# Causal attention layer: input tiles preloaded into the residual buffer, key scratch re-laid so one load fills a head's stack, longer score lead and reordered sync-queue loads

A Trainium2 kernel in raw Bass, reviewed for correctness before it was run.

## The reference

~~~python
import numpy as np
import jax
import jax.numpy as jnp
def _softmax(x, axis=-1):
    return jax.nn.softmax(x, axis=axis)
def _gelu(x):
    return jax.nn.gelu(x, approximate=True)
def _silu(x):
    return jax.nn.silu(x)
def _sigmoid(x):
    return jax.nn.sigmoid(x)
def _layernorm(x, axis=-1, eps=1e-05):
    m = jnp.mean(x, axis=axis, keepdims=True)
    v = jnp.var(x, axis=axis, keepdims=True)
    return (x - m) / jnp.sqrt(v + eps)
def _scatter_add(tgt, idx, src, axis=0):
    return tgt.at[idx].add(src)
def _segment_sum(src, seg, n):
    return jax.ops.segment_sum(src, seg, n)
kernel_name = 'mk_seq_postln_d2_jaxref_r8_15b184'
def setup_inputs(seed: int=0):
    np.random.seed(seed)
    _w = jnp.asarray
    def _L0_attn_setup():
        import jax, jax.numpy as jnp
        import numpy as np
        B, T, D, H = (1, 512, 128, 16)
        DK = D // H
        SCALE = 1.0 / float(np.sqrt(DK))
        NEG = -1000000000.0
        key = jax.random.key(seed)
        k1, k2, k3 = jax.random.split(key, 3)
        x = jax.random.normal(k1, (B, T, D), dtype=jnp.float32)
        Wqkv = jax.random.normal(k2, (3 * D, D), dtype=jnp.float32) * 0.02
        Wout = jax.random.normal(k3, (D, D), dtype=jnp.float32) * 0.02
        return {'x': x, 'Wqkv': Wqkv, 'Wout': Wout}
    _L0_attn_in = _L0_attn_setup()
    def _L0_ffn_setup():
        import jax, jax.numpy as jnp
        import numpy as np
        B, S, D, F, E, K = (2, 256, 128, 256, 8, 2)
        key = jax.random.key(seed)
        ks = jax.random.split(key, 5)
        scale = 0.02
        return {'x': jax.random.normal(ks[0], (B, S, D), dtype=jnp.float32), 'Wg': jax.random.normal(ks[1], (E, D), dtype=jnp.float32) * scale, 'W1': jax.random.normal(ks[2], (E, F, D), dtype=jnp.float32) * scale, 'W2': jax.random.normal(ks[3], (E, F, D), dtype=jnp.float32) * scale, 'W3': jax.random.normal(ks[4], (E, D, F), dtype=jnp.float32) * scale}
    _L0_ffn_in = _L0_ffn_setup()
    def _L1_attn_setup():
        import jax, jax.numpy as jnp
        import numpy as np
        DIM = 128
        NUM_HEADS = 16
        HEAD_DIM = DIM // NUM_HEADS
        def _rope_tables(seq_len, dim, dtype):
            inv_freq = 1.0 / 10000.0 ** (jnp.arange(0, dim, 2, dtype=jnp.float32) / dim)
            t = jnp.arange(seq_len, dtype=jnp.float32)
            freqs = jnp.outer(t, inv_freq)
            return (jnp.cos(freqs).astype(dtype), jnp.sin(freqs).astype(dtype))
        def _apply_rope(x, cos_emb, sin_emb):
            x1 = x[..., 0::2]
            x2 = x[..., 1::2]
            return jnp.concatenate((x1 * cos_emb - x2 * sin_emb, x1 * sin_emb + x2 * cos_emb), axis=-1)
        key = jax.random.key(seed)
        k_x, k_qkv, k_out, k_b = jax.random.split(key, 4)
        B, S, D = (2, 256, DIM)
        x = jax.random.normal(k_x, (B, S, D), dtype=jnp.float32)
        w_qkv = jax.random.normal(k_qkv, (3 * D, D), dtype=jnp.float32) * (1.0 / np.sqrt(D))
        w_out = jax.random.normal(k_out, (D, D), dtype=jnp.float32) * (1.0 / np.sqrt(D))
        b_out = jax.random.normal(k_b, (D,), dtype=jnp.float32) * 0.01
        return {'x': x, 'w_qkv': w_qkv, 'w_out': w_out, 'b_out': b_out}
    _L1_attn_in = _L1_attn_setup()
    def _L1_ffn_setup():
        import jax, jax.numpy as jnp
        import numpy as np
        key = jax.random.key(seed)
        ks = jax.random.split(key, 6)
        B, L, D, E = (4, 256, 128, 4)
        H = 4 * D
        x = jax.random.normal(ks[0], (B, L, D), dtype=jnp.float32)
        rW1 = jax.random.normal(ks[1], (D, 2 * D), dtype=jnp.float32) * (2.0 / D) ** 0.5
        rb1 = jnp.zeros((2 * D,), dtype=jnp.float32)
        rW2 = jax.random.normal(ks[2], (2 * D, E), dtype=jnp.float32) * (2.0 / (2 * D)) ** 0.5
        rb2 = jnp.zeros((E,), dtype=jnp.float32)
        We1 = jax.random.normal(ks[3], (E, D, H), dtype=jnp.float32) * (2.0 / D) ** 0.5
        be1 = jnp.zeros((E, H), dtype=jnp.float32)
        We2 = jax.random.normal(ks[4], (E, H, D), dtype=jnp.float32) * (2.0 / H) ** 0.5
        be2 = jnp.zeros((E, D), dtype=jnp.float32)
        return {'x': x, 'rW1': rW1, 'rb1': rb1, 'rW2': rW2, 'rb2': rb2, 'We1': We1, 'be1': be1, 'We2': We2, 'be2': be2}
    _L1_ffn_in = _L1_ffn_setup()
    _d = {'L0_attn_x': _L0_attn_in['x'], 'L0_attn_Wqkv': _L0_attn_in['Wqkv'], 'L0_attn_Wout': _L0_attn_in['Wout'], 'L0_ffn_Wg': _L0_ffn_in['Wg'], 'L0_ffn_W1': _L0_ffn_in['W1'], 'L0_ffn_W2': _L0_ffn_in['W2'], 'L0_ffn_W3': _L0_ffn_in['W3'], 'L1_attn_w_qkv': _L1_attn_in['w_qkv'], 'L1_attn_w_out': _L1_attn_in['w_out'], 'L1_attn_b_out': _L1_attn_in['b_out'], 'L1_ffn_rW1': _L1_ffn_in['rW1'], 'L1_ffn_rb1': _L1_ffn_in['rb1'], 'L1_ffn_rW2': _L1_ffn_in['rW2'], 'L1_ffn_rb2': _L1_ffn_in['rb2'], 'L1_ffn_We1': _L1_ffn_in['We1'], 'L1_ffn_be1': _L1_ffn_in['be1'], 'L1_ffn_We2': _L1_ffn_in['We2'], 'L1_ffn_be2': _L1_ffn_in['be2']}
    _x0 = _d['L0_attn_x']
    _d['L0_attn_x'] = jax.random.normal(jax.random.fold_in(jax.random.key(seed), 1), (4, 1024, 128), dtype=_x0.dtype)
    del _x0
    return _d
def reference(L0_attn_x, L0_attn_Wqkv, L0_attn_Wout, L0_ffn_Wg, L0_ffn_W1, L0_ffn_W2, L0_ffn_W3, L1_attn_w_qkv, L1_attn_w_out, L1_attn_b_out, L1_ffn_rW1, L1_ffn_rb1, L1_ffn_rW2, L1_ffn_rb2, L1_ffn_We1, L1_ffn_be1, L1_ffn_We2, L1_ffn_be2):
    def _L0_attn_ref(x, Wqkv, Wout):
        import jax, jax.numpy as jnp
        import numpy as np
        B, T, D, H = (1, 512, 128, 16)
        DK = D // H
        SCALE = 1.0 / float(np.sqrt(DK))
        NEG = -1000000000.0
        b, t, d = x.shape
        qkv = jnp.einsum('btd,ed->bte', x, Wqkv)
        qkv = qkv.reshape(b, t, 3, H, DK).transpose(2, 0, 3, 1, 4)
        q, k, v = (qkv[0], qkv[1], qkv[2])
        scores = jnp.einsum('bhtd,bhsd->bhts', q, k) * SCALE
        scores = jnp.clip(scores, -10.0, 10.0)
        mask = jnp.triu(jnp.full((t, t), NEG, dtype=scores.dtype), k=1)
        scores = scores + mask[None, None, :, :]
        attn = jax.nn.softmax(scores, axis=-1)
        out = jnp.einsum('bhts,bhsd->bhtd', attn, v)
        out = out.transpose(0, 2, 1, 3).reshape(b, t, d)
        return jnp.einsum('btd,ed->bte', out, Wout)
    def _L0_ffn_ref(x, Wg, W1, W2, W3):
        import jax, jax.numpy as jnp
        import numpy as np
        B, S, D, F, E, K = (2, 256, 128, 256, 8, 2)
        k = K
        scores = jnp.einsum('bsd,ed->bse', x, Wg)
        topk_scores, topk_idx = jax.lax.top_k(scores, k)
        topk_probs = jax.nn.softmax(topk_scores, axis=-1)
        h1 = jnp.einsum('bsd,efd->bsef', x, W1)
        h2 = jnp.einsum('bsd,efd->bsef', x, W2)
        hidden = jax.nn.silu(h1) * h2
        expert_out = jnp.einsum('bsef,edf->bsed', hidden, W3)
        onehot = jax.nn.one_hot(topk_idx, scores.shape[-1], dtype=x.dtype)
        gating = jnp.einsum('bsk,bske->bse', topk_probs, onehot)
        return jnp.einsum('bse,bsed->bsd', gating, expert_out)
    def _L1_attn_ref(x, w_qkv, w_out, b_out):
        import jax, jax.numpy as jnp
        import numpy as np
        DIM = 128
        NUM_HEADS = 16
        HEAD_DIM = DIM // NUM_HEADS
        def _rope_tables(seq_len, dim, dtype):
            inv_freq = 1.0 / 10000.0 ** (jnp.arange(0, dim, 2, dtype=jnp.float32) / dim)
            t = jnp.arange(seq_len, dtype=jnp.float32)
            freqs = jnp.outer(t, inv_freq)
            return (jnp.cos(freqs).astype(dtype), jnp.sin(freqs).astype(dtype))
        def _apply_rope(x, cos_emb, sin_emb):
            x1 = x[..., 0::2]
            x2 = x[..., 1::2]
            return jnp.concatenate((x1 * cos_emb - x2 * sin_emb, x1 * sin_emb + x2 * cos_emb), axis=-1)
        B, S, D = x.shape
        H, hd = (NUM_HEADS, HEAD_DIM)
        qkv = jnp.einsum('bsd,ed->bse', x, w_qkv)
        q, k, v = jnp.split(qkv, 3, axis=-1)
        q, k, v = (t.reshape(B, S, H, hd).transpose(0, 2, 1, 3) for t in (q, k, v))
        cos_emb, sin_emb = _rope_tables(S, hd, x.dtype)
        q = _apply_rope(q, cos_emb, sin_emb)
        k = _apply_rope(k, cos_emb, sin_emb)
        scores = jnp.einsum('bhqd,bhkd->bhqk', q, k) / jnp.sqrt(jnp.asarray(hd, x.dtype))
        attn = jax.nn.softmax(scores, axis=-1)
        out = jnp.einsum('bhqk,bhkd->bhqd', attn, v)
        out = out.transpose(0, 2, 1, 3).reshape(B, S, D)
        return jnp.einsum('bsd,ed->bse', out, w_out) + b_out
    def _L1_ffn_ref(x, rW1, rb1, rW2, rb2, We1, be1, We2, be2):
        import jax, jax.numpy as jnp
        import numpy as np
        E = We1.shape[0]
        top_k = min(2, E)
        rh = jax.nn.gelu(x @ rW1 + rb1, approximate=False)
        router_logits = rh @ rW2 + rb2
        router_probs = jax.nn.softmax(router_logits, axis=-1)
        expert_weights, expert_indices = jax.lax.top_k(router_probs, top_k)
        one_hot = jax.nn.one_hot(expert_indices, E, dtype=x.dtype)
        token_mask = one_hot.sum(axis=2)
        combine_w = (one_hot * expert_weights[..., None]).sum(axis=2)
        out = jnp.zeros_like(x)
        for e in range(E):
            xi = x * token_mask[..., e:e + 1]
            h = jax.nn.gelu(xi @ We1[e] + be1[e], approximate=False)
            yo = h @ We2[e] + be2[e]
            out = out + yo * combine_w[..., e:e + 1]
        return out
    x = L0_attn_x
    x = _layernorm(x + _L0_attn_ref(x, L0_attn_Wqkv, L0_attn_Wout), axis=-1)
    x = _layernorm(x + _L0_ffn_ref(x, L0_ffn_Wg, L0_ffn_W1, L0_ffn_W2, L0_ffn_W3), axis=-1)
    x = _layernorm(x + _L1_attn_ref(x, L1_attn_w_qkv, L1_attn_w_out, L1_attn_b_out), axis=-1)
    x = _layernorm(x + _L1_ffn_ref(x, L1_ffn_rW1, L1_ffn_rb1, L1_ffn_rW2, L1_ffn_rb2, L1_ffn_We1, L1_ffn_be1, L1_ffn_We2, L1_ffn_be2), axis=-1)
    return x
_drawn_inputs = setup_inputs
def setup_inputs(seed=0):
    import zlib
    import numpy as np
    out = dict(_drawn_inputs(seed))
    spreads = {'L1_ffn_rb1': (0.0, 0.1),
     'L1_ffn_rb2': (0.0, 0.1),
     'L1_ffn_be1': (0.0, 0.1),
     'L1_ffn_be2': (0.0, 0.1)}
    factors = {'L0_attn_Wqkv': 2.831, 'L0_attn_Wout': 3.474, 'L0_ffn_Wg': 2.697, 'L0_ffn_W1': 2.708}
    for name, (base, spread) in spreads.items():
        noise = np.random.default_rng([zlib.crc32(name.encode()), seed]).standard_normal(out[name].shape)
        drawn = base * np.exp(spread * noise) if base else spread * noise
        out[name] = jnp.asarray(drawn.astype(out[name].dtype))
    for name, factor in factors.items():
        out[name] = (out[name] * factor).astype(out[name].dtype)
    return out
~~~

## The kernel before

This version passed the check below.

Parts that the change does not touch are left out, as marked.

~~~python
from contextlib import ExitStack
import numpy as np
import concourse.bass as bass
from concourse import mybir
ALU = mybir.AluOpType
ACT = mybir.ActivationFunctionType
AXX = mybir.AxisListType.X
F32 = mybir.dt.float32
F32R = mybir.dt.float32r
U32 = mybir.dt.uint32
P = 128
B, T, D, H = 4, 1024, 128, 16
DK = D // H
NTOK = B * T
CH = 512
TPC = CH // P
CPB = T // CH
KT = T // P
NT = NTOK // P
HG = 4
G = H // HG
NG = B * G
SLOT = 32
E0, F0 = 8, 256
E1, F1 = 4, 512
NH = E0 * F0 // P
assert NH == E1 * F1 // P
SCALE = float(DK) ** -0.5
CLIP = 10.0
EPS = 1e-5
NS = 2
NP = 4
AHEAD = 2
CP = 6
PAIRS = KT * HG
PAIRS_STEP = 2
SB = 3
PAIR_HEADS = (2, 0, 3, 1)
ROWS = 2 * SLOT
class Causal:
    HEADS = (0, 2, 1, 3)
    LEAD = 3
    NORM_PREV, DIVIDE_PREV, SAVE_PREV = 2, 4, 0
    SAVE_0, NORM_0, DIVIDE_0 = 4, 6, 8
    def __init__(self, sem):
        self.n = 0
        pieces = []
        for qc in range(CPB):
            d = qc * TPC
            for kt in range(d):
                pieces += [("full", [(qc, kt, j, 0, CH)]) for j in self.HEADS]
            pieces += [("first", [(qc, d, j, 0, CH)]) for j in self.HEADS]
            pieces += [("edges", [(qc, d + 3, j, 0, P), (qc, d + 1, j, P, 3 * P)]) for j in self.HEADS]
            pieces += [("twins", [(qc, d + 2, j, 0, 2 * P), (qc, d + 2, j + 1, 2 * P, 2 * P)]) for j in (0, 2)]
        self.slots = [pieces[k:k + 3] for k in range(0, len(pieces), 3)]
        self.N = len(self.slots)
        assert len(pieces) == 3 * self.N and self.N % 2 == 0 and self.N % CP == 0
        self.last_kt = [qc * TPC + 2 for qc in range(CPB)]
        self.where, ends = {}, {}
# ... lines 60 to 65 left out
        self.blocks_at = [sorted((b for b in ends if ends[b] == n), key=lambda b: (b[0], last[b]))
                          for n in range(self.N)]
        self.V = len(ends)
        self.first_chunk = sum(b[0] == 0 for b in ends)
        self.clips = []
        for slot in self.slots:
            runs = []
            for bk, (kind, _) in enumerate(slot):
                if runs and runs[-1][0] == kind:
                    runs[-1][2] += 1
                else:
                    runs.append([kind, bk, 1])
            self.clips.append(runs)
        self.loads = 4 * HG
        self.stacks_loaded = [sem(f"l0_stacks_loaded{p}") for p in range(2)]
        self.zeroed = sem("l0_zeroed")
        self.v_staged = sem("l0_v_staged")
        self.scores_ready = sem("l0_scores_ready")
        self.exp_done = sem("l0_exp_done")
        self.clip_done = sem("l0_clip_done")
        self.pv_done = sem("l0_pv_done")
        self.o_saved = sem("l0_o_saved")
        self.spare_ready = sem("l0_spare_ready")
        self.spare_free = sem("l0_spare_free")
        self.chain = sem("l0_chain")
        self.normed = sem("l0_normed")
    def order_of(self, n):
        out = []
        for k in range(2):
            for bk, (_, parts) in enumerate(self.slots[n]):
                for qc, kt, j, off, w in parts[k:k + 1]:
                    out.append((bk, j, kt, (qc + 1) * CH - w, w, off))
        return out
    def read_by(self, n):
        k = n if n >= 0 else n + self.N
        return sum(len(b) for b in self.blocks_at[:k + 2]) - (0 if n >= 0 else self.V)
    def values_before(self, i):
        return self.V * i
class Full:
    FIRST = PAIRS - 2 * PAIRS_STEP
    TURN_STEPS = (9, 1)
# ... lines 107 to 149 left out
class Chain:
    def __init__(self, eng, sem):
        self.eng, self.sem, self.base, self.n = eng, sem, 0, 0
    def at(self, base):
        self.base, self.n = base, 0
    def link(self, ins, apart=None):
# ... lines 156 to 160 left out
def build_program(nc, d, out):
    with ExitStack() as ctx:
        def sb(name, shape, dt=F32):
            return ctx.enter_context(nc.sbuf_tensor(name, shape, dt))
        def sem(name):
            return ctx.enter_context(nc.semaphore(name))
        with ExitStack() as overlay:
            bank = [overlay.enter_context(nc.psum_tensor(f"bank{i}", [P, CH], F32)) for i in range(4)]
            pair = [overlay.enter_context(nc.psum_tensor(f"hid_pair{i}", [P, 2, CH], F32)) for i in range(2)]
            hbank = [pair[0][:, 0, :], pair[0][:, 1, :], pair[1][:, 0, :], pair[1][:, 1, :]]
        with ExitStack() as overlay:
            causal_o = overlay.enter_context(nc.psum_tensor("causal_o", [P, CH], F32))
            spare = overlay.enter_context(nc.psum_tensor("spare", [P, CH], F32))
            triple = [overlay.enter_context(nc.psum_tensor(f"triple{i}", [P, 3, CH], F32)) for i in range(2)]
        with ExitStack() as overlay:
            sbank = [overlay.enter_context(nc.psum_tensor(f"score{i}", [P, CH], F32)) for i in range(SB)]
            full_o = overlay.enter_context(nc.psum_tensor("full_o", [P, CH], F32))
            ring = [overlay.enter_context(nc.psum_tensor(f"max_pair{i}", [P, 2, CH], F32)) for i in range(2)]
# ... lines 179 to 210 left out
        with ExitStack() as overlay:
            def osb(name, shape, dt=F32):
                return overlay.enter_context(nc.sbuf_tensor(name, shape, dt))
# ... lines 214 to 222 left out
            with ExitStack() as layer_only:
                cprobs = [layer_only.enter_context(nc.sbuf_tensor(f"cprobs{k}", [P, 3, CH], F32)) for k in range(CP)]
            with ExitStack() as layer_only:
                probs = [layer_only.enter_context(nc.sbuf_tensor(f"probs{k}", [P, HG, CH], F32)) for k in range(NP)]
        with ExitStack() as overlay:
# ... lines 228 to 241 left out
            gate_t = osb("gate_t", [2 * E0, CH], F32R)
            xs = [osb(f"xs{i}", [P, TPC, D]) for i in range(2)]
            xt = [osb(f"xt{i}", [P, CH]) for i in range(2)]
            xt2 = xt[1]
            qk_hi = [osb(f"qk_hi{i}", [P, CH]) for i in range(4)]
            qk_lo = [osb(f"qk_lo{i}", [P, CH]) for i in range(4)]
            expert_raw = osb("expert_raw", [2 * E0, E0, P])
            with ExitStack() as layer_only:
                rope_a = layer_only.enter_context(nc.sbuf_tensor("rope_a", [P, T], F32))
                rope_b = layer_only.enter_context(nc.sbuf_tensor("rope_b", [P, T], F32))
                rot = [layer_only.enter_context(nc.sbuf_tensor(f"rot{i}", [P, CH], F32)) for i in range(4)]
            with ExitStack() as layer_only:
                rh = layer_only.enter_context(nc.sbuf_tensor("rh", [P, 2, CH], F32))
                we2 = layer_only.enter_context(nc.sbuf_tensor("we2", [P, NH, P], F32))
        q_scr0 = nc.dram_tensor("q_scr0", [B, 2, P, T], F32, kind="Internal").ap()
        k_scr0 = nc.dram_tensor("k_scr0", [B, 2, P, T], F32, kind="Internal").ap()
        q_scr1 = nc.dram_tensor("q_scr1", [B, H, SLOT, T], F32, kind="Internal").ap()
        k_scr1 = nc.dram_tensor("k_scr1", [B, H, 3 * DK + 2, T], F32, kind="Internal").ap()
        aug_scr = nc.dram_tensor("aug_scr", [2, CPB, P, SLOT], F32, kind="Internal").ap()
        const_loaded = sem("const_loaded")
        w_loaded = sem("w_loaded")
        raw_loaded = [sem(f"raw_loaded{k}") for k in range(2)]
        we2_loaded = sem("we2_loaded")
        rope_loaded = sem("rope_loaded")
        rows_ready = sem("rows_ready")
        w_upper = sem("w_upper")
        w_lower = sem("w_lower")
        fills = sem("fills")
        apart = sem("apart")
        FILLS = 1
# ... lines 272 to 275 left out
        layers = [Causal(sem), Full(sem)]
        class Stage:
            def __init__(self, n):
                self.x_turned = sem(f"st{n}_x_turned")
                self.xt_ready = sem(f"st{n}_xt_ready")
                self.qkv_ready = sem(f"st{n}_qkv_ready")
                self.halves_hi = sem(f"st{n}_halves_hi")
                self.halves_lo = sem(f"st{n}_halves_lo")
                self.v_saved = sem(f"st{n}_v_saved")
                self.stored = sem(f"st{n}_stored")
                self.done = sem(f"st{n}_done")
                if n == 0:
                    self.x_in = [sem(f"st0_x_in{p}") for p in range(2)]
                    self.pair_stored = [sem(f"st0_pair_stored{p}") for p in range(2)]
                    return
                self.norm = sem(f"st{n}_norm")
                self.o_in = sem(f"st{n}_o_in")
                self.o_turned = sem(f"st{n}_o_turned")
                self.ot_ready = sem(f"st{n}_ot_ready")
                self.o_proj = sem(f"st{n}_o_proj")
                self.router_in = sem(f"st{n}_router_in")
                self.gate_pre = sem(f"st{n}_gate_pre")
                self.gate_exp = sem(f"st{n}_gate_exp")
                self.gates = sem(f"st{n}_gates")
                self.gates_turned = sem(f"st{n}_gates_turned")
# ... lines 301 to 320 left out
                if n == 1:
# ... lines 322 to 326 left out
                    self.v_ready = sem("st1_v_ready")
                    self.xt2_turned = sem("st1_xt2_turned")
                    self.xt2_ready = sem("st1_xt2_ready")
                else:
                    self.rh_ready = sem("st2_rh_ready")
        stages = [Stage(n) for n in range(3)]
        block = ctx.enter_context(nc.Block())
        FIRST = [(ident, "ident"), (w_qkv0, "w_qkv0")]
        CONSTS = [(bound, "bound"), (iota8, "iota8"), (w_o[0], "w_o0"), (w_o[1], "w_o1"), (expert_raw, "expert_row")]
        WEIGHTS = [(w_qkv1, "w_qkv1"), (wg, "wg"), (w3, "w3"), (rw1, "rw1"), (rb1, "rb1"), (rw2, "rw2"),
                   (be1, "be1"), (be2, "be2")]
        ALL_CONSTS = 16 * len(CONSTS)
        ALL_W = 16 * (len(WEIGHTS) + 3)
        x_tiles = d["x"].rearrange("(t p) c -> p t c", p=P)
        out_tiles = out.rearrange("(t p) c -> p t c", p=P)
        def bg(i):
            return i // G, i % G
        def rows_of(j):
            r = ROWS * (j * SLOT // ROWS)
            return r, slice(r, r + ROWS)
        def pe_norm(pe, L, chunk, job):
            pe.wait_ge(L.o_saved, chunk + 1)
            if not isinstance(job, int) or job > 0:
                pe.wait_ge(L.spare_free, job)
            for t in range(TPC):
                last = nc.tensor.transpose(spare[:, t * P:(t + 1) * P], o_sb[:, t * P:(t + 1) * P], ident[:, :])
            last.then_inc(L.spare_ready, 1)
        def pe_slot_scores(pe, L, i, p, n):
            if n == 0:
                pe.wait_ge(L.stacks_loaded[p], 16 * L.loads * (i // 2 + 1))
            if not isinstance(i, int) or i > 0 or n >= 2:
                pe.wait_ge(L.exp_done, L.N * i + n - 1)
            for bk, j, kt, q0, w, off in L.order_of(n):
                r, rows = rows_of(j)
                last = nc.tensor.matmul(triple[n % 2][:, bk, off:off + w], k_st[p][rows, j, kt * P:(kt + 1) * P],
                                        q_st[p][rows, q0:q0 + w], start=True, stop=True, tile_position=(r, 0))
            last.then_inc(L.scores_ready, 1)
        def pe_slot_values(pe, L, i, p, n):
            for k, (qc, kt) in enumerate(L.blocks_at[n]):
# ... lines 366 to 399 left out
        def act_slot(act, L, i, n):
            if not isinstance(i, int) or i > 0 or n >= CP:
                act.wait_ge(L.pv_done, L.V * i + L.read_by(n - CP))
            act.wait_ge(L.scores_ready, L.N * i + n + 1)
            nc.scalar.activation(cprobs[n % CP][:, :, :], triple[n % 2][:, :, :], ACT.Exp,
                                 scale=SCALE).then_inc(L.exp_done, 1)
# ... lines 406 to 462 left out
        def dve_fill_values(dve, L):
# ... lines 464 to 466 left out
            for p in range(2):
                nc.vector.memset(v_st[p][:, :, :, DK:DK + 1], 1.0).then_inc(fills, 1)
        def dve_causal(dve, L):
            c = dve_chain[0] = Chain(dve, L.chain)
# ... lines 471 to 476 left out
            dve_save_o(dve, L, CPB * NG - 1, L.V * NG)
            dve_norm(dve, L, 2 * NG - 1, (B - 1) * KT + TPC, G - 1)
        def pool_stage_v(pool, L, i, p):
            b, g = bg(i)
            src = v_all[:, bass.ds(b * KT, KT), bass.ds(g * HG * DK, HG * DK)].rearrange("p t (j c) -> p t j c", c=DK)
            nc.gpsimd.tensor_copy(v_st[p][:, :, :, 0:DK], src).then_inc(L.v_staged, 1)
        def pool_first_values(pool, L):
            pool.wait_ge(fills, FILLS + 4 * (L.n + 1))
            for p in range(2):
                pool_stage_v(pool, L, p, p)
        def pool_next_values(pool, L):
            with pool.Fori(0, NG // 2 - 1) as u:
                for p in range(2):
                    pool.wait_ge(L.pv_done, L.values_before(2 * u + p + 1))
                    pool_stage_v(pool, L, 2 * u + p + 2, p)
        def pool_causal(pool, L):
            for p in range(2):
                nc.gpsimd.memset(k_st[p][:, :, :].bitcast(F32), 0.0).then_inc(L.zeroed, 1)
            nc.gpsimd.memset(pad_rows[:, :], 0.0).then_inc(pads_set, 1)
            pool.wait_ge(stages[0].v_saved, 2 + CPB)
            pool_first_values(pool, L)
            pool.wait_ge(stages[0].v_saved, 2 * B + 2)
            pool.wait_ge(pads_stored, 16 * DK)
            nc.gpsimd.memset(pad_rows[:, :], 1.0).then_inc(pads_set, 1)
            pool_next_values(pool, L)
        def sp_load_causal(sp, L, i, p, heads=range(HG)):
            b, g = bg(i)
            for j in heads:
                def halves(scr, first, n):
                    return scr[bass.ds(b, 1), first:first + n, bass.ds(g * HG * DK + j * DK, DK), :].rearrange(
                        "b t c n -> (b t) c n")
                r = SLOT * j
                for t in range(2):
                    rt = slice(r + 2 * DK * t, r + 2 * DK * (t + 1))
                    sp.dma_start(k_st[p][rt, j, :].bitcast(F32), halves(k_scr0, 0, 2)).then_inc(L.stacks_loaded[p], 16)
                    sp.dma_start(q_st[p][rt, :].bitcast(F32),
                                 halves(q_scr0, t, 1).broadcast_to([2, DK, T])).then_inc(L.stacks_loaded[p], 16)
        def sp_store_pads(sp):
            sp.wait_ge(pads_set, 1)
            for c in range(3 * DK, SLOT):
                sp.dma_start(q_scr1[:, :, c, :].rearrange("b h n -> (b h) n"),
                             pad_rows[:, :]).then_inc(pads_stored, 16)
            sp.wait_ge(pads_set, 2)
            for c in range(3 * DK, 3 * DK + 2):
                sp.dma_start(k_scr1[:, :, c, :].rearrange("b h n -> (b h) n"),
                             pad_rows[:, :]).then_inc(pads_stored, 16)
        def sp_causal(sp, L):
            sp_store_pads(sp)
            for t, name in WEIGHTS:
                sp.dma_start(t[tuple(slice(None) for _ in t.shape)], d[name]).then_inc(w_loaded, 16)
            sp.dma_start(x_tm[:, :, :], x_tiles).then_inc(w_loaded, 16)
            sp.dma_start(b_o1[:, :], d["b_o1"].broadcast_to([P, D])).then_inc(w_loaded, 16)
            sp.dma_start(rb2[:, :], d["rb2"].broadcast_to([P, E1])).then_inc(w_loaded, 16)
            with sp.Fori(0, NG // 2 - 1) as u:
                for k in range(2):
                    i = 2 * u + 2 + k
                    sp.wait_ge(L.scores_ready, L.N * (i - 1))
                    sp_load_causal(sp, L, i, k)
            sp.wait_ge(pads_stored, 16 * (DK + 2))
        def pe_half_pair(pe, L, i, p, m, half, pos, slot):
            if half == 0 and (not isinstance(pos, int) or pos > 1):
                pe.wait_ge(L.ring_free, pos - 1)
            qt, j = m // HG, PAIR_HEADS[m % HG]
            r, rows = rows_of(j)
            ins = nc.tensor.matmul(ring[slot][:, half, :], q_st[p][rows, qt * P:(qt + 1) * P],
                                   k_st[p][rows, j, half * CH:(half + 1) * CH], start=True, stop=True,
                                   tile_position=(r, 0))
            if half == 1:
                ins.then_inc(L.ring_ready, 1)
        def pe_full_norm(pe, L, chunk, pos, slot):
            pe.wait_ge(L.o_saved, chunk + 1)
            pe.wait_ge(L.ring_free, pos - 1)
            for t in range(TPC):
                last = nc.tensor.transpose(ring[slot][:, 0, t * P:(t + 1) * P], o_sb[:, t * P:(t + 1) * P],
                                           ident[:, :])
            last.then_inc(L.ring_ready, 1)
        def pe_score(pe, L, i, p, e):
# ... lines 554 to 560 left out
            nc.tensor.matmul(sbank[L.score_bank(e)][:, :], k_st[p][rows, j, kt * P:(kt + 1) * P],
                             q_st[p][rows, q0:q0 + w], start=True, stop=True,
                             tile_position=(r, 0)).then_inc(L.scores_ready, 1)
        def pe_full_values(pe, L, i, p, s):
            qc, kt, q0, w, last_step = L.steps[s]
# ... lines 566 to 575 left out
        def pe_full_round(pe, L, i, p, prev, nxt):
            k = 0
            base = L.ring_base(i)
            for s in range(L.S):
# ... lines 580 to 582 left out
                for j in range(HG):
                    if ahead:
                        pe_score(pe, L, ahead[0], ahead[1], HG * ahead[2] + j)
                    if pairs:
                        up, m = pairs[j // 2]
                        if up and m == 0 and j == 0:
                            pe.wait_ge(L.stacks_loaded[1 - p], 16 * L.loads * ((i + 1) // 2 + 1))
                        pe_half_pair(pe, L, i + up, (1 - p) if up else p, m, j % 2, base + k, L.ring_slot(i, k))
                        k += j % 2
# ... lines 592 to 599 left out
        def pe_full(pe, L):
            pe.wait_ge(L.stacks_loaded[0], 16 * L.loads)
            for m in range(L.FIRST):
                for half in range(CPB):
# ... lines 604 to 612 left out
        def act_full_exp(act, L, i, s):
            act.wait_ge(L.pv_done, i * L.S + s + 1)
            for j in range(HG):
                e = HG * s + j
                act.wait_ge(L.scores_ready, L.E * i + e + 1)
                nc.scalar.activation(probs[s % NP][:, j, :], sbank[L.score_bank(e)][:, :], ACT.Exp,
                                     scale=SCALE).then_inc(L.exp_done, 1)
# ... lines 620 to 705 left out
        def pool_full(pool, L):
            for p in range(2):
                nc.gpsimd.memset(k_st[p][:, :, :].bitcast(F32), 0.0).then_inc(L.zeroed, 1)
            pool_first_values(pool, L)
            pool_next_values(pool, L)
        def sp_load_full(sp, L, i, p):
            b, g = bg(i)
            for j in range(HG):
                r = SLOT * j
                sp.dma_start(k_st[p][r:r + 3 * DK + 2, j, :].bitcast(F32),
                             k_scr1[bass.ds(b, 1), bass.ds(g * HG + j, 1), :, :].rearrange("b h c n -> (b h) c n")
                             ).then_inc(L.stacks_loaded[p], 16)
            sp.dma_start(q_st[p][:, :].bitcast(F32),
                         q_scr1[bass.ds(b, 1), bass.ds(g * HG, HG), :, :].rearrange("b h c n -> (b h) c n")
                         ).then_inc(L.stacks_loaded[p], 16)
        def sp_load_aug(sp, L, i, p, half):
            sp.wait_ge(L.negmax_ready[half], i + 1)
# ... lines 723 to 729 left out
        def sp_full(sp, L):
# ... lines 731 to 736 left out
            with sp.Fori(0, NG // 2 - 1) as u:
                for k in range(2):
                    i = 2 * u + 2 + k
                    sp.wait_ge(L.scores_ready, L.E * (i - 1))
                    sp_load_full(sp, L, i, k)
                    sp_load_aug(sp, L, i - 1, 1 - k, 1)
                    sp_load_aug(sp, L, i, k, 0)
            sp_load_aug(sp, L, NG - 1, 1, 1)
        def pe_turn_tiles(dst, src):
            for t in range(TPC):
                last = nc.tensor.transpose(dst[:, t * P:(t + 1) * P], src[:, t, :], ident[:, :])
            return last
        def pe_qkv(st, w, x, par):
            for a in range(2):
                nc.tensor.matmul(hbank[2 * par + a], w[:, a, :], x[:, :], start=True, stop=True)
            for t in range(TPC):
                last = nc.tensor.matmul(bank[par][:, t * P:(t + 1) * P], x[:, t * P:(t + 1) * P], w[:, 2, :],
                                        start=True, stop=True)
            last.then_inc(st.qkv_ready, 1)
        def sp_store_halves(sp, st, c, b, hh):
            sp.wait_ge(st.halves_lo, 2 * (c + 1))
            sp.wait_ge(st.halves_hi, 2 * (c + 1))
            for a, scr, order in ((0, q_scr1, "hhl"), (1, k_scr1, "hlh")):
                for t, what in enumerate(order):
                    src = qk_hi[a] if what == "h" else qk_lo[a]
                    dst = scr[bass.ds(b, 1), :, DK * t:DK * (t + 1), hh * CH:(hh + 1) * CH].rearrange(
                        "b h c n -> (b h) c n")
                    sp.dma_start(dst, src[:, :]).then_inc(st.stored, 16)
        STORES = 6 * 16
        def sp_store_pair(sp, st, c, b, hh):
            sp.wait_ge(st.halves_lo, 2 * (c + 1))
            sp.wait_ge(st.halves_hi, 2 * (c + 1))
            for a, scr in ((0, q_scr0), (1, k_scr0)):
                for t, half in enumerate((qk_hi, qk_lo)):
                    dst = scr[bass.ds(b, 1), t, :, hh * CH:(hh + 1) * CH].rearrange("b c n -> (b c) n")
                    sp.dma_start(dst, half[2 * hh + a][:, :]).then_inc(st.pair_stored[hh], 16)
        PAIR = 4 * 16
        class Beside:
            pass
        plan = [Beside(), Beside()]
        for pl, steps in ((plan[0], (1, 3, 4, 5, 6, 7, 8, 9, 10, 11, None, 12, 13, 14)),
                          (plan[1], (1, 2, None, None, None, None, 2, 4, 6, 8, 10, 11, 12, 14))):
            (pl.y_turn, pl.norm2, pl.x2_turn, pl.q, pl.k, pl.v,
             pl.o_turn, pl.o_proj, pl.norm, pl.x_turn, pl.hidden, pl.router, pl.weigh, pl.g_turn) = steps
        SPC = NH
        n_exp = [E0, E1]
        h_banks, h_lead = [2, 4], [1, 2]
# ... lines 784 to 786 left out
        def slice_of(n):
            return slice(n * P, (n + 1) * P)
        def pe_hidden(pe, st, c, par, n, layer):
            pe.wait_ge(st.s_done, c * SPC + n + 1)
            if n == 0:
                pe.wait_ge(st.x_lower, c + 1)
            if layer == 0:
                pe.wait_ge(st.u_done, c * SPC + n + 1)
            for k in range(2 if layer == 0 else 1):
                for a, (w, x) in enumerate(((w_hi[k], x_hi[par]), (w_lo[k], x_hi[par]), (w_hi[k], x_lo[par]))):
                    last = nc.tensor.matmul(hbank[2 * k + n % h_banks[layer]], w[:, slice_of(n)], x[:, :], start=(a == 0),
                                            stop=(a == 2))
            last.then_inc(st.h_ready, 1)
# ... lines 800 to 805 left out
        def pe_beside(pe, st, n, back, front, par, layer):
            pl = plan[layer]
            if back is not None:
# ... lines 809 to 813 left out
                if n == pl.x2_turn:
                    pe.wait_ge(st.norm2, back + 1)
                    pe_turn_tiles(bank[2], x_out).then_inc(st.xt2_turned, 1)
                for k, at in enumerate((pl.q, pl.k)):
                    if n == at:
# ... lines 819 to 831 left out
            if front is not None:
                if n == pl.o_turn:
                    pe.wait_ge(st.o_in, front + 1)
                    pe_turn_tiles(bank[3], os_).then_inc(st.o_turned, 1)
                if n == pl.o_proj:
                    pe.wait_ge(st.ot_ready, front + 1)
# ... lines 838 to 843 left out
                if n == pl.x_turn:
                    pe.wait_ge(st.norm, front + 1)
                    pe_turn_tiles(bank[3], xs[par]).then_inc(st.x_turned, 1)
                if n == pl.hidden:
                    pe.wait_ge(st.xt_ready, front + 1)
# ... lines 849 to 893 left out
        def pe_end(pe, st, layer):
            pe.wait_ge(rows_ready, 1)
            for n in range(SPC):
                pe_beside(pe, st, n, None, 0, 0, layer)
            pe.wait_ge(w_lower, 2 if layer == 0 else 3)
            if layer == 1:
                pe.wait_ge(we2_loaded, 16)
# ... lines 901 to 909 left out
        def act_beside(act, st, n, back, front, par, layer):
# ... lines 911 to 921 left out
            if front is not None:
# ... lines 923 to 925 left out
                if n == pl.x_turn:
                    act.wait_ge(st.x_turned, front + 1)
                    nc.scalar.activation(xt[0][:, :], bank[3][:, :], ACT.Copy).then_inc(st.xt_ready, 1)
                    nc.scalar.activation(x_hi[par][:, :], bank[3][:, :], ACT.Copy).then_inc(st.x_upper, 1)
# ... lines 930 to 965 left out
        def act_end(act, st, layer):
            for n in range(SPC):
                act_beside(act, st, n, None, 0, 0, layer)
                if n == plan[layer].o_turn:
                    for k in range(2 if layer == 0 else 1):
                        act.wait_ge(raw_loaded[k], 16 * (layer + 1) if k == 0 else 16)
                        nc.scalar.activation(w_hi[k][:, :], w_raw[k][:, :], ACT.Copy).then_inc(w_upper, 1)
            act_chunk(act, st, 0, 0, None, 1, layer)
# ... lines 974 to 1037 left out
        def dve_beside(dve, st, n, back, front, par, layer):
# ... lines 1039 to 1075 left out
            if front is not None:
                if n == pl.o_turn - 1:
                    nc.vector.tensor_copy(os_[:, :, :], o_tm[:, bass.ds(front * TPC, TPC), :]).then_inc(st.o_in, 1)
                if n == pl.o_proj:
                    fc.at(front * FRONT_LINKS[layer] + layer)
# ... lines 1081 to 1088 left out
                if n == pl.norm:
                    dve.wait_ge(st.rstd, front + 1)
                    dve_normalise(res[0], xs[par], 0).then_inc(st.norm, 1)
                if n == pl.x_turn:
                    dve.wait_ge(st.x_upper, front + 1)
# ... lines 1094 to 1102 left out
        BACK_LINKS = 2
        FRONT_LINKS = [13, 16]
# ... lines 1105 to 1157 left out
        def pool_end(pool, st, layer):
            pc = Chain(pool, st.pool_chain)
            for c in range(2):
                pool_rstd(pool, pc, st.stats, st.rstd, 0, c + 1)
            with pool.Fori(0, 2 * B - 2) as c:
                pc.at(2 + 2 * c)
                pool_back(pool, pc, st, c, layer)
                pool_rstd(pool, pc, st.stats, st.rstd, 0, c + 3)
            for c in (2 * B - 2, 2 * B - 1):
                pc.at(2 + 2 * (2 * B - 2) + c - (2 * B - 2))
                pool_back(pool, pc, st, c, layer)
        @block.sync
        def _(sp):
            def load_x(c):
                sp.dma_start(xs[c % 2][:, :, :], x_tiles[:, bass.ds(c * TPC, TPC), :]).then_inc(st.x_in[c % 2], 16)
            st = stages[0]
            for t, name in FIRST:
                sp.dma_start(t[tuple(slice(None) for _ in t.shape)], d[name]).then_inc(first_loaded, 16)
            load_x(0)
            load_x(1)
            for t, name in CONSTS:
                sp.dma_start(t[tuple(slice(None) for _ in t.shape)], d[name]).then_inc(const_loaded, 16)
            for b in range(B):
                for hh in range(2):
                    c = 2 * b + hh
                    sp_store_pair(sp, st, c, b, hh)
                    if b < B - 1:
                        sp.wait_ge(st.x_turned, c + 1)
                        sp.dma_start(xs[hh][:, :, :],
                                     x_tiles[:, bass.ds((c + 2) * TPC, TPC), :]).then_inc(st.x_in[hh], 16)
                    if 2 <= c < 6:
                        i = (c - 2) // 2
                        if c == 2:
                            for k in range(2):
                                sp.wait_ge(st.pair_stored[k], PAIR * 2)
                        sp.wait_ge(layers[0].zeroed, i + 1)
                        sp_load_causal(sp, layers[0], i, i, (0, 1) if c % 2 == 0 else (2, 3))
            for hh in range(2):
                sp.wait_ge(st.pair_stored[hh], PAIR * (B + 1))
            sp_causal(sp, layers[0])
            sp.wait_ge(layers[0].normed, CPB * NG)
            for k, name in enumerate(("w1", "w2")):
                sp.dma_start(w_raw[k][:, :], d[name]).then_inc(raw_loaded[k], 16)
            sp.dma_start(rope_a[:, :], d["rope_a"]).then_inc(rope_loaded, 16)
            sp.dma_start(rope_b[:, :], d["rope_b"]).then_inc(rope_loaded, 16)
            st = stages[1]
            with sp.Fori(0, B) as b:
                for hh in range(2):
                    c = 2 * b + hh
                    sp_store_halves(sp, st, c, b, hh)
                    sp.wait_ge(st.stored, STORES * (c + 1))
                    sp.wait_ge(st.v_saved, c + 1)
                    sp.wait_ge(st.x_kept, c + 1)
                    sp.sem_inc(st.done, 1)
            sp_full(sp, layers[1])
            sp.wait_ge(layers[1].normed, CPB * NG)
            sp.dma_start(w_raw[0][:, :], d["we1"]).then_inc(raw_loaded[0], 16)
            sp.dma_start(we2[:, :, :], d["we2"]).then_inc(we2_loaded, 16)
            st = stages[2]
            with sp.Fori(0, 2 * B) as c:
                sp.wait_ge(st.norm2, c + 1)
                sp.dma_start(out_tiles[:, bass.ds(c * TPC, TPC), :], x_out[:, :, :]).then_inc(st.stored, 16)
                sp.wait_ge(st.stored, 16 * (c + 1))
                sp.sem_inc(st.done, 1)
# ... lines 1222 to 1230 left out
        def _(act):
            st = stages[0]
            with act.Fori(0, B) as u:
                for par in range(2):
                    c = 2 * u + par
                    act.wait_ge(st.x_turned, c + 1)
                    nc.scalar.activation(xt[par][:, :], bank[3 - par][:, :], ACT.Copy).then_inc(st.xt_ready, 1)
                    act.wait_ge(st.qkv_ready, c + 1)
# ... lines 1239 to 1244 left out
            act_causal(act, layers[0])
            act.wait_ge(w_loaded, ALL_W)
            act_end(act, stages[1], 0)
            act.wait_ge(stages[1].done, 2 * B + 1)
# ... lines 1249 to 1251 left out
        def _(dve):
# ... lines 1253 to 1263 left out
            st = stages[0]
            with dve.Fori(0, B) as u:
                for par in range(2):
                    c = 2 * u + par
                    dve.wait_ge(st.qkv_ready, c + 1)
                    for a in range(2):
                        dve.wait_ge(st.halves_hi, 2 * c + a + 1)
                        nc.vector.tensor_tensor(qk_lo[2 * par + a][:, :].bitcast(F32R), hbank[2 * par + a],
                                                qk_hi[2 * par + a][:, :], ALU.subtract).then_inc(st.halves_lo, 1)
                    nc.vector.tensor_copy(v_all[:, bass.ds(c * TPC, TPC), :],
                                          bank[par][:, :].rearrange("p (t c) -> p t c", c=D)).then_inc(st.v_saved, 1)
            dve.wait_ge(const_loaded, ALL_CONSTS)
            dve_causal(dve, layers[0])
            dve.wait_ge(w_loaded, ALL_W)
            dve.wait_ge(layers[0].normed, CPB * NG)
            dve_end(dve, stages[1], 0)
            dve.wait_ge(stages[1].done, 2 * B + 1)
            dve_full(dve, layers[1])
            dve.wait_ge(layers[1].normed, CPB * NG)
            dve_end(dve, stages[2], 1)
        @block.tensor
        def _(pe):
            pe.wait_ge(first_loaded, 16 * len(FIRST))
            st = stages[0]
            with pe.Fori(0, B) as u:
                for par in range(2):
                    c = 2 * u + par
                    pe.wait_ge(st.x_in[par], 16 * (u + 1))
                    pe_turn_tiles(bank[3 - par], xs[par]).then_inc(st.x_turned, 1)
                    pe.wait_ge(st.xt_ready, c + 1)
                    pe.wait_ge(st.v_saved, c + 1)
                    pe_qkv(st, w_qkv0, xt[par], par)
            pe.wait_ge(st.v_saved, 2 * B + 2)
            pe.wait_ge(const_loaded, ALL_CONSTS)
            pe_causal(pe, layers[0])
            pe.wait_ge(w_loaded, ALL_W)
            pe_end(pe, stages[1], 0)
            pe.wait_ge(stages[1].done, 2 * B + 1)
            pe_full(pe, layers[1])
            pe_end(pe, stages[2], 1)
_IN_NAMES = ["x", "ident", "bound", "expert_row", "iota8", "w_qkv0", "w_qkv1", "w_o0", "w_o1", "rope_a",
             "rope_b", "b_o1", "wg", "w1", "w2", "w3", "rw1", "rb1", "rw2", "rb2", "we1", "be1", "we2", "be2"]
def _layout(i):
    f = np.float32
    a = {k: np.asarray(v) for k, v in i.items()}
    c = np.ascontiguousarray
    o = {"x": a["L0_attn_x"].reshape(NTOK, D), "ident": np.eye(P, dtype=f)}
    o["bound"] = np.repeat(np.triu(np.full((P, P), np.exp(CLIP), f))[:, None], 2, axis=1)
    er = np.zeros((2 * E0, E0, P), f)
# ... lines 1313 to 1315 left out
    o["iota8"] = np.tile(np.arange(E0, dtype=f), (P, 1))
# ... lines 1317 to 1325 left out
    o["rope_a"] = c(np.tile(np.concatenate([cos, sin]), (H, 1)))
    o["rope_b"] = c(np.tile(np.concatenate([-sin, cos]), (H, 1)))
# ... lines 1328 to 1344 left out
def kernel(**inputs):
# ... lines 1346 to 1349 left out
    aps = {k: nc.dram_tensor(f"in_{k}", arrays[f"in_{k}"].shape, F32, kind="ExternalInput").ap() for k in _IN_NAMES}
    out = nc.dram_tensor("out_dram", (NTOK, D), F32, kind="ExternalOutput").ap()
# ... lines 1352 to 1355 left out
~~~

## The change

The change removes DMA work and waiting around the first attention layer. The input is loaded once, in eight chunks, straight into `x_tm`, so the stage 0 transposes read it there and the later second load of `x` disappears. `k_scr0` is laid out per head so that one broadcast DMA fills all 32 key rows of a head, which cuts the loads per head from four to three. Group 2's stack is fetched before the pads and group 3's before the weights, and scores run four slots ahead of the value matmuls, with the vector engine's save and divide steps moved by one slot to match.

~~~diff
--- before.py
+++ after.py
@@ -38,11 +38,11 @@
 PAIR_HEADS = (2, 0, 3, 1)
 ROWS = 2 * SLOT
 class Causal:
     HEADS = (0, 2, 1, 3)
-    LEAD = 3
-    NORM_PREV, DIVIDE_PREV, SAVE_PREV = 2, 4, 0
-    SAVE_0, NORM_0, DIVIDE_0 = 4, 6, 8
+    LEAD = 4
+    NORM_PREV, DIVIDE_PREV, SAVE_PREV = 2, 5, 1
+    SAVE_0, NORM_0, DIVIDE_0 = 5, 6, 9
     def __init__(self, sem):
         self.n = 0
         pieces = []
         for qc in range(CPB):
@@ -75,9 +75,9 @@
                     runs[-1][2] += 1
                 else:
                     runs.append([kind, bk, 1])
             self.clips.append(runs)
-        self.loads = 4 * HG
+        self.loads = 3 * HG
         self.stacks_loaded = [sem(f"l0_stacks_loaded{p}") for p in range(2)]
         self.zeroed = sem("l0_zeroed")
         self.v_staged = sem("l0_v_staged")
         self.scores_ready = sem("l0_scores_ready")
@@ -253,9 +253,9 @@
             with ExitStack() as layer_only:
                 rh = layer_only.enter_context(nc.sbuf_tensor("rh", [P, 2, CH], F32))
                 we2 = layer_only.enter_context(nc.sbuf_tensor("we2", [P, NH, P], F32))
         q_scr0 = nc.dram_tensor("q_scr0", [B, 2, P, T], F32, kind="Internal").ap()
-        k_scr0 = nc.dram_tensor("k_scr0", [B, 2, P, T], F32, kind="Internal").ap()
+        k_scr0 = nc.dram_tensor("k_scr0", [B, H, 2, DK, T], F32, kind="Internal").ap()
         q_scr1 = nc.dram_tensor("q_scr1", [B, H, SLOT, T], F32, kind="Internal").ap()
         k_scr1 = nc.dram_tensor("k_scr1", [B, H, 3 * DK + 2, T], F32, kind="Internal").ap()
         aug_scr = nc.dram_tensor("aug_scr", [2, CPB, P, SLOT], F32, kind="Internal").ap()
         const_loaded = sem("const_loaded")
@@ -284,9 +284,9 @@
                 self.v_saved = sem(f"st{n}_v_saved")
                 self.stored = sem(f"st{n}_stored")
                 self.done = sem(f"st{n}_done")
                 if n == 0:
-                    self.x_in = [sem(f"st0_x_in{p}") for p in range(2)]
+                    self.x_in = sem("st0_x_in")
                     self.pair_stored = [sem(f"st0_pair_stored{p}") for p in range(2)]
                     return
                 self.norm = sem(f"st{n}_norm")
                 self.o_in = sem(f"st{n}_o_in")
@@ -335,9 +335,9 @@
         CONSTS = [(bound, "bound"), (iota8, "iota8"), (w_o[0], "w_o0"), (w_o[1], "w_o1"), (expert_raw, "expert_row")]
         WEIGHTS = [(w_qkv1, "w_qkv1"), (wg, "wg"), (w3, "w3"), (rw1, "rw1"), (rb1, "rb1"), (rw2, "rw2"),
                    (be1, "be1"), (be2, "be2")]
         ALL_CONSTS = 16 * len(CONSTS)
-        ALL_W = 16 * (len(WEIGHTS) + 3)
+        ALL_W = 16 * (len(WEIGHTS) + 2)
         x_tiles = d["x"].rearrange("(t p) c -> p t c", p=P)
         out_tiles = out.rearrange("(t p) c -> p t c", p=P)
         def bg(i):
             return i // G, i % G
@@ -501,17 +501,17 @@
             pool_next_values(pool, L)
         def sp_load_causal(sp, L, i, p, heads=range(HG)):
             b, g = bg(i)
             for j in heads:
-                def halves(scr, first, n):
-                    return scr[bass.ds(b, 1), first:first + n, bass.ds(g * HG * DK + j * DK, DK), :].rearrange(
-                        "b t c n -> (b t) c n")
-                r = SLOT * j
+                keys = k_scr0[bass.ds(b, 1), bass.ds(g * HG + j, 1), :, :, :].rearrange("b h t c n -> (b h) (t c) n")
+                sp.dma_start(k_st[p][SLOT * j:SLOT * (j + 1), j, :].bitcast(F32),
+                             keys.broadcast_to([2, 2 * DK, T])).then_inc(L.stacks_loaded[p], 16)
+                at = bass.ds(g * HG * DK + j * DK, DK)
                 for t in range(2):
-                    rt = slice(r + 2 * DK * t, r + 2 * DK * (t + 1))
-                    sp.dma_start(k_st[p][rt, j, :].bitcast(F32), halves(k_scr0, 0, 2)).then_inc(L.stacks_loaded[p], 16)
-                    sp.dma_start(q_st[p][rt, :].bitcast(F32),
-                                 halves(q_scr0, t, 1).broadcast_to([2, DK, T])).then_inc(L.stacks_loaded[p], 16)
+                    queries = q_scr0[bass.ds(b, 1), t:t + 1, at, :].rearrange("b t c n -> (b t) c n")
+                    r = SLOT * j + 2 * DK * t
+                    sp.dma_start(q_st[p][r:r + 2 * DK, :].bitcast(F32),
+                                 queries.broadcast_to([2, DK, T])).then_inc(L.stacks_loaded[p], 16)
         def sp_store_pads(sp):
             sp.wait_ge(pads_set, 1)
             for c in range(3 * DK, SLOT):
                 sp.dma_start(q_scr1[:, :, c, :].rearrange("b h n -> (b h) n"),
@@ -520,15 +520,18 @@
             for c in range(3 * DK, 3 * DK + 2):
                 sp.dma_start(k_scr1[:, :, c, :].rearrange("b h n -> (b h) n"),
                              pad_rows[:, :]).then_inc(pads_stored, 16)
         def sp_causal(sp, L):
+            sp.wait_ge(L.scores_ready, L.N)
+            sp_load_causal(sp, L, 2, 0)
             sp_store_pads(sp)
+            sp.wait_ge(L.scores_ready, 2 * L.N)
+            sp_load_causal(sp, L, 3, 1)
             for t, name in WEIGHTS:
                 sp.dma_start(t[tuple(slice(None) for _ in t.shape)], d[name]).then_inc(w_loaded, 16)
-            sp.dma_start(x_tm[:, :, :], x_tiles).then_inc(w_loaded, 16)
             sp.dma_start(b_o1[:, :], d["b_o1"].broadcast_to([P, D])).then_inc(w_loaded, 16)
             sp.dma_start(rb2[:, :], d["rb2"].broadcast_to([P, E1])).then_inc(w_loaded, 16)
-            with sp.Fori(0, NG // 2 - 1) as u:
+            with sp.Fori(1, NG // 2 - 1) as u:
                 for k in range(2):
                     i = 2 * u + 2 + k
                     sp.wait_ge(L.scores_ready, L.N * (i - 1))
                     sp_load_causal(sp, L, i, k)
@@ -765,11 +768,12 @@
         STORES = 6 * 16
         def sp_store_pair(sp, st, c, b, hh):
             sp.wait_ge(st.halves_lo, 2 * (c + 1))
             sp.wait_ge(st.halves_hi, 2 * (c + 1))
-            for a, scr in ((0, q_scr0), (1, k_scr0)):
+            for a in range(2):
                 for t, half in enumerate((qk_hi, qk_lo)):
-                    dst = scr[bass.ds(b, 1), t, :, hh * CH:(hh + 1) * CH].rearrange("b c n -> (b c) n")
+                    n = slice(hh * CH, (hh + 1) * CH)
+                    dst = q_scr0[b, t, :, n] if a == 0 else k_scr0[b, :, t, :, n]
                     sp.dma_start(dst, half[2 * hh + a][:, :]).then_inc(st.pair_stored[hh], 16)
         PAIR = 4 * 16
         class Beside:
             pass
@@ -1168,24 +1172,21 @@
                 pool_back(pool, pc, st, c, layer)
         @block.sync
         def _(sp):
             def load_x(c):
-                sp.dma_start(xs[c % 2][:, :, :], x_tiles[:, bass.ds(c * TPC, TPC), :]).then_inc(st.x_in[c % 2], 16)
+                tiles = slice(c * TPC, (c + 1) * TPC)
+                sp.dma_start(x_tm[:, tiles, :], x_tiles[:, tiles, :]).then_inc(st.x_in, 16)
             st = stages[0]
             for t, name in FIRST:
                 sp.dma_start(t[tuple(slice(None) for _ in t.shape)], d[name]).then_inc(first_loaded, 16)
-            load_x(0)
-            load_x(1)
+            for c in range(2 * B):
+                load_x(c)
             for t, name in CONSTS:
                 sp.dma_start(t[tuple(slice(None) for _ in t.shape)], d[name]).then_inc(const_loaded, 16)
             for b in range(B):
                 for hh in range(2):
                     c = 2 * b + hh
                     sp_store_pair(sp, st, c, b, hh)
-                    if b < B - 1:
-                        sp.wait_ge(st.x_turned, c + 1)
-                        sp.dma_start(xs[hh][:, :, :],
-                                     x_tiles[:, bass.ds((c + 2) * TPC, TPC), :]).then_inc(st.x_in[hh], 16)
                     if 2 <= c < 6:
                         i = (c - 2) // 2
                         if c == 2:
                             for k in range(2):
@@ -1284,13 +1285,16 @@
         @block.tensor
         def _(pe):
             pe.wait_ge(first_loaded, 16 * len(FIRST))
             st = stages[0]
-            with pe.Fori(0, B) as u:
+            for u in range(B):
                 for par in range(2):
                     c = 2 * u + par
-                    pe.wait_ge(st.x_in[par], 16 * (u + 1))
-                    pe_turn_tiles(bank[3 - par], xs[par]).then_inc(st.x_turned, 1)
+                    pe.wait_ge(st.x_in, 16 * (c + 1))
+                    for t in range(TPC):
+                        last = nc.tensor.transpose(bank[3 - par][:, t * P:(t + 1) * P], x_tm[:, c * TPC + t, :],
+                                                   ident[:, :])
+                    last.then_inc(st.x_turned, 1)
                     pe.wait_ge(st.xt_ready, c + 1)
                     pe.wait_ge(st.v_saved, c + 1)
                     pe_qkv(st, w_qkv0, xt[par], par)
             pe.wait_ge(st.v_saved, 2 * B + 2)
~~~

## The check

The check is the build for the chip, then a run in the instruction-level simulator with its race detector on. The run must end, and the outputs must be finite and agree with the reference within bounds. The ways it can end:

A. it passes
B. a data race: two accesses to the same memory (SBUF, PSUM or DRAM) that nothing orders, a PSUM bank conflict among them
C. a semaphore race: a wait that different increments can meet, or an increment or clear that is not ordered with a wait and can change what the wait sees
D. deadlock or hang: instructions wait on each other for ever, whether the build finds the cycle, the simulator stops, or the run times out
E. NaN or inf turns up in an output or on the way
F. wrong values: finite, but they differ from the reference by more than the check allows
G. a read of memory that was never written or still holds another tile's data, or an access out of bounds
H. the build refuses the kernel: no space, an operand or instruction that the hardware rules do not allow, or a check of the builder such as low-precision accumulation
I. the chip stops the program with an error

## The review, before the run

**Input loads and `x_in`.** SP now runs `for c in range(2 * B): load_x(c)` with nothing between the calls. Eight DMAs, each ending in `.then_inc(st.x_in, 16)`, are therefore in flight together on one semaphore, whose total is 128.

PE waits `pe.wait_ge(st.x_in, 16 * (c + 1))`, that is 16, 32, ..., 128. Only 128 equals the total of what has been issued. The value 16 can be reached by the increment of any of the eight loads, or by parts of several.

The Trainium skill's "DMA: Bandwidth & Descriptors" page says DMAs from one issuing engine do not complete in FIFO order. It also says that a wait of 16·(k+1) on a shared semaphore can pass before DMA k has landed, and asks for one semaphore per in-flight slot. So the transpose of `x_tm[:, c * TPC + t, :]` is not ordered after the load of chunk c for c = 0 to 6.

The old code kept one load in flight per semaphore: `x_in[c % 2]`, with `sp.wait_ge(st.x_turned, c + 1)` before the refill. That wait is gone. The other visible waits follow the same discipline:
- `first_loaded` and `const_loaded` are separate and waited at their totals.
- `raw_loaded` is split in two.
- `pads_stored` reaches `16 * DK` before the second batch can be issued, because `pads_set` 2 comes after it.

This is the place that deserves the least trust. It could be safe only if the detector takes DMAs of one queue as completing in order.

**Later readers of `x_tm`.** PE's last wait, 128, is the total. DVE follows through `x_turned`, `xt_ready` and `qkv_ready`, so stage 1 residual reads are ordered. `x_tm` had to be live through the causal layer and stage 1 already, so it should not alias the stage overlays. Safe.

**`w_loaded`.** Eight WEIGHTS plus `b_o1` and `rb2` make 10 DMAs. `ALL_W = 16 * (len(WEIGHTS) + 2)` is 160. Safe.

**`stacks_loaded`.** Each head issues one key and two query DMAs, so 3·4 = 12 per group, which matches `self.loads = 3 * HG`. Stage 0 issues 6 + 6 for groups 0 and 1. Groups 2 and 3 are explicit, and `sp.Fori(1, NG // 2 - 1)` covers 4 to 15. Each refill waits for `L.N * (i - 1)` scores, so the stack being overwritten has been read. Safe.

**Key layout.** The store `k_scr0[b, :, t, :, n]` is [16, 8, 512] against a [128, 512] source, and partition 8h + c maps to (h, c). The load gives hi(8), lo(8), repeated twice, which is the old row order hi, lo, hi, lo. Element counts match (2·16·T against 32·T). The old code already passed DMAs with such unequal shapes. Safe.

**DRAM order.** The first reads still follow `pair_stored` at `PAIR * 2`, and the groups from 2 on follow `PAIR * (B + 1)`. Stores for other `b` are disjoint. Safe.

**Lead and rings.** There are 36 pieces, so N = 12. Scores for slot n + 4 need exps through slot n + 2. Those need values only through slot n − 3, because `CP` is 6 and `read_by` adds one slot. PE has already issued those values. `triple` parity survives the wrap because N is even.

**Save, norm and divide.** Chunk 0 ends in slot 3, and the first chunk 1 block ends in slot 4. Saving at DVE slot 5 needs the exp of slot 5, whose scores PE issued at step 1. `NORM_0` at PE step 6 needs `DIVIDE_PREV` at DVE slot 5, which needs PE step 2. No cycle found, although parts of those bodies are not shown.

**Pads.** SP now waits for N scores before storing pads, and Pool blocks on `pads_stored`. The values of groups 0 and 1 were staged earlier, so PE reaches N and 2N without Pool. No deadlock.

**Numerics and space.** The arithmetic is unchanged and there are no new buffers.

A 0.15, B 0.06, C 0.71, D 0.03, E 0.01, F 0.01, G 0.01, H 0.02, I 0.00

Forecast: C

## The result

The version failed with a semaphore race.

~~~text
SemaphoreRace: PE (I-5664) waits for semaphore $156 st0_x_in >= 16, which can be met by SP (I-54) (incremented it to 16) and also by SP (I-61) (incremented it to 128): on hardware the wait may pass after either.
~~~

## The repair

A later version passed the same check. Against the failing version:

~~~diff
--- before.py
+++ after.py
@@ -279,19 +279,19 @@
                 self.x_turned = sem(f"st{n}_x_turned")
                 self.xt_ready = sem(f"st{n}_xt_ready")
                 self.qkv_ready = sem(f"st{n}_qkv_ready")
                 self.halves_hi = sem(f"st{n}_halves_hi")
                 self.halves_lo = sem(f"st{n}_halves_lo")
                 self.v_saved = sem(f"st{n}_v_saved")
                 self.stored = sem(f"st{n}_stored")
                 self.done = sem(f"st{n}_done")
                 if n == 0:
-                    self.x_in = sem("st0_x_in")
+                    self.x_in = [sem(f"st0_x_in{c}") for c in range(2 * B)]
                     self.pair_stored = [sem(f"st0_pair_stored{p}") for p in range(2)]
                     return
                 self.norm = sem(f"st{n}_norm")
                 self.o_in = sem(f"st{n}_o_in")
                 self.o_turned = sem(f"st{n}_o_turned")
                 self.ot_ready = sem(f"st{n}_ot_ready")
                 self.o_proj = sem(f"st{n}_o_proj")
                 self.router_in = sem(f"st{n}_router_in")
                 self.gate_pre = sem(f"st{n}_gate_pre")
@@ -1168,19 +1168,19 @@
                 pool_back(pool, pc, st, c, layer)
                 pool_rstd(pool, pc, st.stats, st.rstd, 0, c + 3)
             for c in (2 * B - 2, 2 * B - 1):
                 pc.at(2 + 2 * (2 * B - 2) + c - (2 * B - 2))
                 pool_back(pool, pc, st, c, layer)
         @block.sync
         def _(sp):
             def load_x(c):
                 tiles = slice(c * TPC, (c + 1) * TPC)
-                sp.dma_start(x_tm[:, tiles, :], x_tiles[:, tiles, :]).then_inc(st.x_in, 16)
+                sp.dma_start(x_tm[:, tiles, :], x_tiles[:, tiles, :]).then_inc(st.x_in[c], 16)
             st = stages[0]
             for t, name in FIRST:
                 sp.dma_start(t[tuple(slice(None) for _ in t.shape)], d[name]).then_inc(first_loaded, 16)
             for c in range(2 * B):
                 load_x(c)
             for t, name in CONSTS:
                 sp.dma_start(t[tuple(slice(None) for _ in t.shape)], d[name]).then_inc(const_loaded, 16)
             for b in range(B):
                 for hh in range(2):
@@ -1283,19 +1283,19 @@
             dve.wait_ge(layers[1].normed, CPB * NG)
             dve_end(dve, stages[2], 1)
         @block.tensor
         def _(pe):
             pe.wait_ge(first_loaded, 16 * len(FIRST))
             st = stages[0]
             for u in range(B):
                 for par in range(2):
                     c = 2 * u + par
-                    pe.wait_ge(st.x_in, 16 * (c + 1))
+                    pe.wait_ge(st.x_in[c], 16)
                     for t in range(TPC):
                         last = nc.tensor.transpose(bank[3 - par][:, t * P:(t + 1) * P], x_tm[:, c * TPC + t, :],
                                                    ident[:, :])
                     last.then_inc(st.x_turned, 1)
                     pe.wait_ge(st.xt_ready, c + 1)
                     pe.wait_ge(st.v_saved, c + 1)
                     pe_qkv(st, w_qkv0, xt[par], par)
             pe.wait_ge(st.v_saved, 2 * B + 2)
             pe.wait_ge(const_loaded, ALL_CONSTS)
~~~

## Why

The fault is one semaphore shared by eight DMAs in flight, with waits on its intermediate values.

On the sync queue, the new code issues every input chunk without a wait between them:

`for c in range(2 * B):`
`load_x(c)`

`B` is 4, so there are eight loads. Each ends in `.then_inc(st.x_in, 16)`, and `st.x_in` is now the single semaphore `sem("st0_x_in")`. Its final value is 8 · 16 = 128.

The tensor engine waits `pe.wait_ge(st.x_in, 16 * (c + 1))` before it transposes `x_tm[:, c * TPC + t, :]`. The eight thresholds are 16, 32, up to 128. Each is meant to say that chunks 0 to c have landed.

Below 128 the semaphore cannot say that. It counts increments and does not identify which load made them. Only the threshold 128 needs every load.

The numbers in the message fit this. A threshold of 16 occurs only at c = 0, so the reported wait is the first trip, with `u` 0 and `par` 0. SP I-54 "incremented it to 16", which makes it the first load in issue order. SP I-61 "incremented it to 128", which makes it the eighth. The numbers 54 to 61 are eight consecutive instructions, one per load.

Nothing orders the completion of the last load after PE's first wait. The first wait can therefore be met by either load, and the tool names these two as the ends of the range. By the same arithmetic the waits at 32 to 112 are open too, but the message reports only the first.

The earlier version did not have this. It used `x_in[c % 2]`, and SP waited `sp.wait_ge(st.x_turned, c + 1)` before issuing the next load on the same semaphore. At most one load per semaphore was in flight. The change removed both the second semaphore and that wait.

Three edits of the repair remove the fault, and they belong together:
- `self.x_in = [sem(f"st0_x_in{c}") for c in range(2 * B)]` gives one semaphore per chunk.
- `.then_inc(st.x_in[c], 16)` makes each semaphore receive exactly one DMA.
- `pe.wait_ge(st.x_in[c], 16)` waits for the whole count of that one DMA.

Each threshold can now be reached only when its own chunk's load is complete. This is a cure and not a silencing, because the wait now names the data that the transposes read. The loads remain all in flight together, so the overlap is kept. The unrolled `for u in range(B)` on the tensor engine, already in the failing version, supplies the Python value of `c` that indexes the list.

The repair touches nothing else, and the repaired version passed. The new `k_scr0` layout, `self.loads = 3 * HG`, `ALL_W`, the `LEAD` of 4 with its moved steps, and the reordered body of `sp_causal` have no part in the failure.

A single wait for 128 before the first transpose should also be sound, at the price of the overlap with the loads (not run). The evidence does not show whether the failing version would have computed wrong values; it was stopped by the detector.

## On a chip

It could do harm on a chip: the Trainium skill's page "DMA: Bandwidth & Descriptors" says that such a wait can pass before the earlier load has landed, and reports stale partitions observed on trn2 in one program of this shape. Here the transposes could take unloaded bytes of `x_tm` into Q, K and V of the first layer. No chip run of this kernel is shown, so how often it would happen is open.

## The review in hindsight

The forecast was right, for the reason the tool gave. The deciding step was to set the thresholds against what had been issued: eight loads "in flight together on one semaphore", waits of 16 to 128, and "Only 128 equals the total of what has been issued."

Comparing with the old code closed the matter. The review found that `sp.wait_ge(st.x_turned, c + 1)` had kept one load in flight per semaphore and that this wait was gone.

It left one reservation: the code "could be safe only if the detector takes DMAs of one queue as completing in order". The run settles that it does not. All eight loads come from SP, and the message still says that I-61 can meet the wait for 16.

The parts in which it found no fault (key layout, load counts, lead, pads) came through the repaired run unchanged.

## What to carry to other kernels

When a change turns paced loads into a burst, list for each semaphore how many DMAs can be in flight on it and compare every wait with the total that can have been issued on it by the time the wait passes. Unless the uncounted loads are ordered after the wait or after the counted ones have landed, a wait below that total does not say which load has landed, even when all the loads come from one queue. Give each in-flight load its own semaphore, as the repair did. When a wait is removed because its buffer is no longer reused, check whether it was also what kept a semaphore to one DMA at a time.
